# A change to a kernel

A Trainium2 kernel in raw Bass. Each change is traced through the code before it is run; then its result is given, and at the end why.

## The inputs

From the reference program:

~~~python
kernel_name = 'mk_seq_preln_d1_jaxref_r8_92be91'
_drawn_inputs = setup_inputs
def setup_inputs(seed: int=0):
    np.random.seed(seed)
    _w = jnp.asarray
    def _L0_attn_setup():
        import jax, jax.numpy as jnp
        import numpy as np
        B, L, D = (2, 256, 256)
        H, HK = (32, 8)
        HD = D // H
        W = 128
        key = jax.random.key(seed)
        ks = jax.random.split(key, 5)
        s = 1.0 / np.sqrt(D).astype(np.float32)
        return {'x': jax.random.normal(ks[0], (B, L, D), jnp.float32), 'wq': jax.random.normal(ks[1], (D, D), jnp.float32) * s, 'wk': jax.random.normal(ks[2], (D, HK * HD), jnp.float32) * s, 'wv': jax.random.normal(ks[3], (D, HK * HD), jnp.float32) * s, 'wo': jax.random.normal(ks[4], (D, D), jnp.float32) * s}
    _L0_attn_in = _L0_attn_setup()
    def _L0_ffn_setup():
        import jax, jax.numpy as jnp
        import numpy as np
        E, TOPK, H, I, NSH = (8, 2, 256, 640, 2)
        B, S = (2, 128)
        key = jax.random.key(seed)
        ks = jax.random.split(key, 8)
        sc = 0.02
        return {'x': jax.random.normal(ks[0], (B, S, H), dtype=jnp.float32), 'w_router': jax.random.normal(ks[1], (E, H), dtype=jnp.float32), 'wg': jax.random.normal(ks[2], (E, I, H), dtype=jnp.float32) * sc, 'wu': jax.random.normal(ks[3], (E, I, H), dtype=jnp.float32) * sc, 'wd': jax.random.normal(ks[4], (E, H, I), dtype=jnp.float32) * sc, 'sg': jax.random.normal(ks[5], (NSH, I, H), dtype=jnp.float32) * sc, 'su': jax.random.normal(ks[6], (NSH, I, H), dtype=jnp.float32) * sc, 'sd': jax.random.normal(ks[7], (NSH, H, I), dtype=jnp.float32) * sc}
    _L0_ffn_in = _L0_ffn_setup()
    _d = {'L0_attn_x': _L0_attn_in['x'], 'L0_attn_wq': _L0_attn_in['wq'], 'L0_attn_wk': _L0_attn_in['wk'], 'L0_attn_wv': _L0_attn_in['wv'], 'L0_attn_wo': _L0_attn_in['wo'], 'L0_ffn_w_router': _L0_ffn_in['w_router'], 'L0_ffn_wg': _L0_ffn_in['wg'], 'L0_ffn_wu': _L0_ffn_in['wu'], 'L0_ffn_wd': _L0_ffn_in['wd'], 'L0_ffn_sg': _L0_ffn_in['sg'], 'L0_ffn_su': _L0_ffn_in['su'], 'L0_ffn_sd': _L0_ffn_in['sd']}
    _x0 = _d['L0_attn_x']
    _d['L0_attn_x'] = jax.random.normal(jax.random.fold_in(jax.random.key(seed), 1), (2, 1024, 256), dtype=_x0.dtype)
    del _x0
    return _d
def setup_inputs(seed=0):
    import zlib
    import numpy as np
    out = dict(_drawn_inputs(seed))
    spreads = {}
    factors = {'L0_ffn_w_router': 3.41, 'L0_ffn_wg': 2.991, 'L0_ffn_wu': 2.963, 'L0_ffn_wd': 2.961}
    for name, (base, spread) in spreads.items():
        noise = np.random.default_rng([zlib.crc32(name.encode()), seed]).standard_normal(out[name].shape)
        drawn = base * np.exp(spread * noise) if base else spread * noise
        out[name] = jnp.asarray(drawn.astype(out[name].dtype))
    for name, factor in factors.items():
        out[name] = (out[name] * factor).astype(out[name].dtype)
    return out
~~~

## The kernel

This version passes the check below. Parts that the changes do not touch are left out, as marked.

~~~python
from contextlib import ExitStack
import numpy as np
import concourse.bass as bass
from concourse import mybir
P = 128
B, L, D = 2, 1024, 256
T = B * L
NT = T // P
H, KV, HD = 32, 8, 8
REP = H // KV
BAND = 128
E, TOPK, I, NSH = 8, 2, 640, 2
KD = D // P
KI = I // P
NC = 4
CT = T // NC
TPC = CT // P
NG = B * KV
EPS = 1e-5
MASKED = -10000000000.0
LEAST = -88.7
SCALE = 1.0 / float(np.sqrt(np.float32(HD)))
BOUNDED = 40.0
ROUNDING = 1.02
# ... lines 25 to 34 stand in the diff
assert KI * D == BW
WSLOTS = 4
PRODUCTS = ((0, 0), (0, 1), (1, 0))
UP_PRODUCTS = ((0, 0), (1, 0), (0, 1))
ALU = mybir.AluOpType
ACT = mybir.ActivationFunctionType
# ... lines 41 to 47 left out
QC, KT = L // 512, L // P
FIRST = 1
QP, QW = L // (2 * P), 2 * P
RING = 12
BUFS = 3
LAG = 3
def slot_of(e):
    return (e + 2) % WSLOTS
def tiles_of(a):
    masked = [2 * a, 2 * a - 1 if a else 2, 2 * a + 1]
    return masked + [kt for kt in range(KT) if kt not in masked]
UNIT = [(a, kt) for a in range(QP) for kt in tiles_of(a)]
UNITS = len(UNIT)
def source_of(a):
    return a * KT
def below_of(a):
    return a * KT + 1
def own_of(a):
    return a * KT + 2
# ... lines 67 to 92 left out
    order, at = [], [[] for _ in range(UNITS)]
# ... lines 94 to 104 left out
        at[j].sort(key=lambda v: (-v[0], order.index(v[1])))
    return {k: i for i, k in enumerate(order)}, at
VALUE_NO, VALUES_AT = value_order()
# ... lines 108 to 119 left out
def build(nc, x, wq, wk, wv, wo, wr, wexp, wsh, out):
    q_scr = nc.dram_tensor("q_scr", [PARTS, NG, HD, REP * L], BF16).ap()
    k_scr = nc.dram_tensor("k_scr", [PARTS, NG * HD, L], BF16).ap()
    shift_scr = nc.dram_tensor("shift_scr", [NG, SHIFT_ROWS, REP * KT, P], BF16).ap()
# ... lines 124 to 127 left out
    with ctx:
        def sb(name, shape, dt=F32):
            return ctx.enter_context(nc.sbuf_tensor(name, shape, dt))[tuple(slice(None) for _ in shape)]
        def sem(name):
            return ctx.enter_context(nc.semaphore(name))
        xres = sb("xres", [P, NT, D])
        ident = sb("ident", [P, P])
        stats = sb("stats", [P, TPC, 6])
        meanvar = sb("meanvar", [P, TPC, 2])
        rstd = sb("rstd", [P, TPC])
# ... lines 138 to 165 left out
        before = sb("before", [P, P], BF16)
# ... lines 167 to 186 left out
        def carve(n):
            a = arena[:, top[0]:top[0] + n]
            top[0] += n
            assert top[0] <= ARENA, top[0]
            return a
# ... lines 192 to 194 left out
        xn1 = carve(2 * TPC * D).rearrange("p (s t d) -> p s t d", s=2, d=D)
# ... lines 196 to 200 left out
        gkst = carve(L // 2).bitcast(BF16)
        top[0] = WSLOT
        xnc = carve(TPC * D).rearrange("p (t d) -> p t d", d=D)
# ... lines 204 to 206 left out
        assert top[0] <= ring_end
# ... lines 208 to 210 left out
        pos_hot = [xres[:, TPC:3 * TPC, :].rearrange("p t d -> p (t d)").rearrange("p (t q) -> p t q", t=NT),
# ... lines 212 to 217 left out
        wk_sb = carve(KD * KV * HD).rearrange("p (k n) -> p k n", k=KD)
        wv_sb = carve(KD * KV * HD).rearrange("p (k n) -> p k n", k=KD)
        after_w = top[0]
        bandmask = carve((2 * KT - 1) * P)
        maxjunk = carve(2 * L).rearrange("p (s k) -> p s k", s=2)
# ... lines 223 to 226 left out
        assert after_w <= top[0] <= 2 * WSLOT
        raw = at("raw", [P, 2, BW], F32, 2 * WSLOT + top[0])
        carve(2 * BW)
        assert top[0] <= after_masks
        top[0] = after_masks
        vaug = carve(NG * KT * 32).rearrange("p (g t c) -> p g t c", g=NG, t=KT)
        vst = carve(2 * KT * 32).rearrange("p (s t c) -> p s t c", s=2, t=KT)
        qst = carve(2 * REP // 2 * L // 2).bitcast(BF16).rearrange("p (s h q) -> p s h q", s=2, h=REP // 2)
        kst = carve(2 * L // 2).bitcast(BF16).rearrange("p (s k) -> p s k", s=2)
        rowmax = carve(REP * KT)
        headsum = carve(2 * 32 // 2).bitcast(BF16).rearrange("p (w c) -> p w c", w=2)
        squares = carve(2 * 3 * CT // 2).bitcast(BF16).rearrange("p (s m t) -> p s m t", s=2, m=3)
        norms = carve(NC)
# ... lines 240 to 246 stand in the diff
        assert top[0] <= ARENA - QC * 512
        top[0] = ARENA - QC * 512
        osb = carve(QC * 512).rearrange("p (s q) -> p s q", s=QC)
        xsb = xres[:, 0:2, :]
        x2_words = x2T[:, :, :, :].rearrange("p w k t -> p (w k t)")
        xsT = x2_words[:, 0:2 * 2 * D].rearrange("p (s w k t) -> p s w k t", s=2, w=2, k=KD)
# ... lines 253 to 257 left out
        ps = ctx.enter_context(nc.psum_tensor("ps", [P, 8, 512], F32))[:, :, :]
        w_in, const = sem("w_in"), sem("const")
        dve_step, pool_step = sem("dve_step"), sem("pool_step")
        a_xn, a_tp, a_xT, a_proj, a_v, a_vsb = (sem(n) for n in ("a_xn", "a_tp", "a_xT", "a_proj", "a_v", "a_vsb"))
        a_p0, a_rem, a_p1, a_p2 = (sem(n) for n in ("a_p0", "a_rem", "a_p1", "a_p2"))
        qk_stored = [sem("qk_stored0"), sem("qk_stored1")]
        shift_stored = sem("shift_stored")
        m_in, m_scores, m_free, m_t, m_shift = (sem(n) for n in ("m_in", "m_scores", "m_free", "m_t", "m_shift"))
        m_step = sem("m_step")
        st_in = [sem("st_in0"), sem("st_in1")]
        s_ready, s_free, masked, p_free, acc_free = (sem(n) for n in ("s_ready", "s_free", "masked", "p_free", "acc_free"))
        v_staged, merged, keep_ready = sem("v_staged"), sem("merged"), sem("keep_ready")
        o_stored = [sem("o_stored0"), sem("o_stored1")]
        c_in, c_oT, c_proj, c_xn, c_kept, c_tp = (sem(n) for n in ("c_in", "c_oT", "c_proj", "c_xn", "c_kept", "c_tp"))
        c_xT, c_xTc, c_lg, c_lsb = (sem(n) for n in ("c_xT", "c_xTc", "c_lg", "c_lsb"))
        r_exp, r_sel, r_rank, r_hot, r_table, r_tiles, r_index = (sem(n) for n in (
            "r_exp", "r_sel", "r_rank", "r_hot", "r_table", "r_tiles", "r_index"))
        w_raw, w_stored = [sem("w_raw0"), sem("w_raw1")], [sem("w_stored0"), sem("w_stored1")]
        w_hi, w_split, w_ready = sem("w_hi"), sem("w_split"), sem("w_ready")
        w_loaded = [sem(f"w_loaded{n}") for n in range(WSLOTS)]
        c_xlo, s_hi, s_split, e_xlo, e_hThi, r_pos, r_pos_hot, r_place = (sem(n) for n in (
            "c_xlo", "s_hi", "s_split", "e_xlo", "e_hThi", "r_pos", "r_pos_hot", "r_place"))
        s_gu, s_act, s_hid, s_down, s_out = (sem(n) for n in ("s_gu", "s_act", "s_hid", "s_down", "s_out"))
        e_in = [sem("e_in0"), sem("e_in1")]
        e_tx, e_xT, e_gu, e_act, e_hid, e_th, e_hT, e_mm, e_y = (sem(n) for n in (
            "e_tx", "e_xT", "e_gu", "e_act", "e_hid", "e_th", "e_hT", "e_mm", "e_y"))
        row_out = [sem(f"row_out{c}") for c in range(NC)]
        e_added = [sem("e_added0"), sem("e_added1")]
        y_free, now_ix = sem("y_free"), sem("now_ix")
# ... lines 287 to 300 stand in the diff
        QK_STORE = 16 * 3
        STACK_IN = 16 * 2 * PARTS
        PAIR_IN = 2 * (STACK_IN + 16)
        block = ctx.enter_context(nc.Block())
        def wait_apart(eng, what, value):
            eng.wait_ge(what, value)
            eng.sem_inc(apart, 1)
        def layernorm(eng, src, dst, base, n0, xn_done, round_):
            n = n0
            for t in range(TPC):
                nc.vector.bn_stats(stats[:, t, :], src(t)).then_inc(dve_step, 1)
                n += 1
            for t in range(TPC):
                wait_apart(eng, dve_step, base + n0 + t + 1)
                nc.vector.bn_aggr(meanvar[:, t, :], stats[:, t, :]).then_inc(dve_step, 1)
                n += 1
            eng.wait_ge(dve_step, base + n)
            nc.vector.tensor_scalar(rstd[:, :], meanvar[:, :, 1], EPS, None, ALU.add).then_inc(ln_var, 1)
            eng.wait_ge(ln_sd, round_)
            nc.vector.reciprocal(rstd[:, :], rstd[:, :]).then_inc(dve_step, 1)
            n += 1
            eng.wait_ge(dve_step, base + n)
            for t in range(TPC):
                last = nc.vector.tensor_scalar(dst(t), src(t), meanvar[:, t, 0:1], rstd[:, t:t + 1],
                                               ALU.subtract, ALU.mult)
                if t < TPC - 1:
                    last.then_inc(dve_step, 1)
                    n += 1
            last.then_inc(xn_done, 1)
            return n
        LEAST_PAIRS = TOPK * T // P // 2
        def for_pairs(eng, ahead, body):
            pairs = eng.value_load(last_pairs[0:1, 0:1], min_val=LEAST_PAIRS - 2, max_val=NTILE // 2 - 2)
            with eng.Fori(0, LEAST_PAIRS - ahead) as i:
                body(i)
            with eng.Fori(LEAST_PAIRS - ahead, NTILE // 2 - ahead) as i:
                with eng.If(pairs > i + (ahead - 2)):
                    body(i)
            return pairs
        q_rows = q_scr.rearrange("a n d (h l) -> a (n d h) l", l=L)
        def store_parts(eng, c):
            b, qc = divmod(c, QC)
            for m in range(3):
                eng.wait_ge(a_p2, c * 3 + m + 1)
                r0, r = (b * (H * HD) + m * P, P) if m < 2 else (b * (KV * HD), KV * HD)
                rows = (q_rows if m < 2 else k_scr)[:, r0:r0 + r, qc * CT:(qc + 1) * CT]
                eng.dma_start(rows.rearrange("a r t -> r a t"), parts[0:r, qc, m, :, :]).then_inc(qk_stored[qc], 16)
        @block.sync
        def _(sp):
            def load_rows(eng, t0, t1, c):
                eng.dma_start(xres[:, t0:t1, :], x[t0 * P:t1 * P, :].rearrange("(t p) d -> p t d", p=P)) \
                    .then_inc(x_in[c], 16)
            load_rows(sp, 0, TPC // 2, 0)
            for one in (*qk_stored, m_scores, shift_stored, *o_stored, c_proj, c_kept, m_shift, s_hid, s_out, e_xT,
                        e_hid, e_hT, e_y, e_xlo, e_mm, *w_stored, a_vsb, a_normax, c_lsb):
                sp.sem_inc(one, FIRST)
            sp.sem_inc(w_split, 2)
            for c in range(1, NC):
                load_rows(sp, c * TPC, (c + 1) * TPC, c)
            sp.wait_ge(zero_ready, 1)
            for n in range(2):
                sp.dma_start(shift_scr[n * 8:(n + 1) * 8].rearrange("n a r q -> (n a r) q")
                             .rearrange("(p x) q -> p (x q)", p=P),
                             zero.bitcast(BF16)[:, 0:512]).then_inc(shift_stored, 16)
            def load_all_products(n):
                for r in range(PARTS):
                    sp.dma_start(gqst[r * 24:(r + 1) * 24, :, :],
                                 q_scr[:, ds(n, 1)].rearrange("a o d x -> (o d) a x")).then_inc(m_in, 16)
                    sp.dma_start(gkst[r * 24:(r + 1) * 24, :],
                                 k_scr[r, ds(n * HD, HD), :].unsqueeze(1).to_broadcast([HD, PARTS, L])) \
# ... lines 371 to 377 stand in the diff
                            .then_inc(st_in[s], 16)
                        sp.dma_start(kst[r0:r0 + m * HD, s, :],
                                     k_scr[r, ds(n * HD, HD), :].unsqueeze(1).to_broadcast([HD, m, L])) \
                            .then_inc(st_in[s], 16)
                        r0 += m * HD
            for c in range(NC - 1):
                store_parts(sp, c)
                if c == QC - 1:
                    for n in range(QC):
                        sp.wait_ge(qk_stored[n], QK_STORE + FIRST)
                    sp.wait_ge(const, N_CONST)
                    for n in range(2):
                        load_stack(n, n)
# ... lines 391 to 397 stand in the diff
            sp.wait_ge(u_flag, 1)
            with sp.If(sp.value_load(flag[0:1, 0:1], min_val=0, max_val=1) > 0):
                for qc in range(QC):
                    sp.wait_ge(qk_stored[qc], B * QK_STORE + FIRST)
                with sp.Fori(0, NG) as n:
                    sp.wait_ge(m_scores, n * (REP * KT) + FIRST)
                    load_all_products(n)
                    sp.wait_ge(m_shift, n + 1 + FIRST)
                    sp.dma_start(shift_scr[ds(n, 1)].rearrange("o a r q -> r (o a) q"), shift[0:REP * KT, :, :]) \
# ... lines 407 to 425 stand in the diff
            def store_acc(n, qc):
                sp.wait_ge(acc_free, n * QC + (2 + qc + 1))
                for h in range(REP):
                    sp.dma_start(o_scr[qc, ds(n, 1), h, :, :].rearrange("o r t -> (o r) t"),
                                 osb[32 * h:32 * h + 2 * HD, qc, :]).then_inc(o_stored[qc], 16)
# ... lines 431 to 458 left out
            for qc in range(QC):
                sp.wait_ge(qk_stored[qc], B * QK_STORE + FIRST)
# ... lines 461 to 466 left out
            def load_sums(c):
                b, qc = divmod(c, QC)
                for k in range(KD):
                    for part, dst in ((0, numer), (1, denom)):
                        n0 = b * KV + k * (KV // 2)
                        sp.dma_start(dst[:, k, :], o_scr[qc, n0:n0 + KV // 2, :, part * HD:(part + 1) * HD, :]
                                     .rearrange("n h d t -> (n h) d t")).then_inc(c_in, 16)
            sp.wait_ge(o_stored[0], 16 * REP * KV + FIRST)
            load_sums(0)
            group_io(NG - 1, 1, False, False, False)
            for c in range(1, NC):
                b, qc = divmod(c, QC)
                sp.wait_ge(o_stored[qc], 16 * REP * KV * (b + 1) + FIRST)
# ... lines 480 to 482 left out
            for qc in range(QC):
                sp.wait_ge(o_stored[qc], 16 * REP * NG + FIRST)
# ... lines 485 to 494 left out
            def store_rows(c):
                sp.wait_ge(s_out, c * TPC + TPC + FIRST)
                sp.dma_start(out[c * CT:(c + 1) * CT, :].rearrange("(t p) d -> p t d", p=P),
                             xres[:, c * TPC:(c + 1) * TPC, :]).then_inc(row_out[c], 16)
            for c in range(NC - 1):
                store_rows(c)
            sp.wait_ge(c_lsb, NC + FIRST)
            sp.wait_ge(c_kept, 16 * NC + FIRST)
# ... lines 503 to 510 left out
            for e in range(WSLOTS, E):
                tiles = sp.value_load(tile_end[0:1, e - WSLOTS:e - WSLOTS + 1], min_val=0, max_val=NTILE)
                sp.wait_ge(e_mm, tiles + FIRST)
# ... lines 514 to 518 left out
        def _(pool):
# ... lines 520 to 525 left out
            nc.gpsimd.affine_select(out=ident[:, :], in_=ident[:, :], compare_op=ALU.not_equal, fill=1.0, base=0,
                                    pattern=[[-1, P]], channel_multiplier=1).then_inc(ident_ready, 1)
            nc.gpsimd.memset(zero[:, :], 0.0).then_inc(zero_ready, 1)
            pool.wait_ge(zero_ready, 1)
# ... lines 530 to 532 left out
            for w, rows in enumerate((REP * HD, HD)):
                step(nc.gpsimd.affine_select(out=headsum[:, w, :], in_=headsum[:, w, :], compare_op=ALU.is_ge, fill=0.0,
                                             base=0, pattern=[[-rows, 32]], channel_multiplier=1))
                nc.gpsimd.affine_select(out=headsum[:, w, :], in_=headsum[:, w, :], compare_op=ALU.is_ge, fill=0.0,
                                        base=rows - 1, pattern=[[rows, 32]], channel_multiplier=-1) \
                    .then_inc(first_const, 1)
            nc.gpsimd.memset(ones_row[:, :], 1.0).then_inc(const, 1)
            step(nc.gpsimd.memset(before[:, :], 1.0))
            nc.gpsimd.affine_select(out=before[:, :], in_=before[:, :], compare_op=ALU.is_gt, fill=0.0, base=0,
                                    pattern=[[1, P]], channel_multiplier=-1).then_inc(const, 1)
            nc.gpsimd.memset(onesb[:, :], 1.0).then_inc(const, 1)
            nc.gpsimd.iota(steps[:, :], [[1, NTILE]], base=0, channel_multiplier=0,
                           allow_small_or_imprecise_dtypes=True).then_inc(const, 1)
            nc.gpsimd.memset(tile_first[:, :], 1.0).then_inc(const, 1)
            nc.gpsimd.iota(adds_before[:, :].rearrange("p (i a) -> p i a", a=2), [[16, NTILE // 2], [16, 2]], base=0,
                           channel_multiplier=0, allow_small_or_imprecise_dtypes=True).then_inc(const, 1)
            nc.gpsimd.iota(row_no[:, :], [[0, NTILE]], base=0, channel_multiplier=1,
                           allow_small_or_imprecise_dtypes=True).then_inc(const, 1)
            nc.gpsimd.iota(column[:, :], [[1, P]], base=0, channel_multiplier=0,
                           allow_small_or_imprecise_dtypes=True).then_inc(const, 1)
            nc.gpsimd.iota(token_less_T[:, :], [[P, NT]], base=-T, channel_multiplier=1,
                           allow_small_or_imprecise_dtypes=True).then_inc(const, 1)
            nc.gpsimd.iota(tile_starts[:, :], [[P, NTILE + 1]], base=0, channel_multiplier=0,
                           allow_small_or_imprecise_dtypes=True).then_inc(const, 1)
            for p in range(2):
                pool.wait_ge(e_added[p], 16)
            nc.gpsimd.iota(prio[:, :, :], [[0, NT], [-1, E]], base=E, channel_multiplier=0,
                           allow_small_or_imprecise_dtypes=True).then_inc(const, 1)
# ... lines 561 to 566 stand in the diff
                                         base=(KT - 1) * P, pattern=[[-1, wide]], channel_multiplier=1))
            nc.gpsimd.affine_select(out=bandmask[:, :], in_=bandmask[:, :], compare_op=ALU.is_ge, fill=0.0,
                                    base=BAND - (KT - 1) * P, pattern=[[1, wide]], channel_multiplier=-1) \
                .then_inc(band_ready, 1)
            for keep, own in ((keep_own, True), (keep_below, False)):
                step(nc.gpsimd.memset(keep[:, :], 1.0))
# ... lines 573 to 575 left out
            def keep_part(dst, src, own):
                nc.gpsimd.affine_select(
                    out=dst, in_=src, compare_op=ALU.is_ge if own else ALU.is_gt, fill=0.0, base=0,
                    pattern=[[0, REP], [-1 if own else 1, P]], channel_multiplier=1 if own else -1).then_inc(masked, 1)
# ... lines 580 to 612 left out
            def add(j, i, p, n):
# ... lines 614 to 617 left out
                nc.gpsimd.indirect_dma_start(
                    out=out, in_=ysb[:, p, :], in_offset=None, compute_op=ALU.add,
# ... lines 620 to 623 left out
            pool.wait_ge(c_kept, 16 * NC + FIRST)
# ... lines 625 to 632 left out
            for c in range(NC):
                pool.wait_ge(row_out[c], 16)
            def pair_rows(i):
                for p in range(2):
# ... lines 637 to 639 left out
                    add(j, i, p, i * 4 + (p * 2 + 6))
            pairs = for_pairs(pool, 2, pair_rows)
            for j in range(4):
                add(pairs * 2 + j, pairs + j // 2, j % 2, pairs * 4 + (j + 5))
        @block.scalar
        def _(act):
            act.sem_inc(s_free, BUFS)
            def root(n):
                act.wait_ge(ln_var, n)
                nc.scalar.activation(rstd[:, :], rstd[:, :], ACT.Sqrt).then_inc(ln_sd, 1)
            def xT1_out(c):
# ... lines 651 to 667 stand in the diff
                act.dma_start(dst, w.rearrange("(k p) n -> p k n", p=P)).then_inc(w_in, 16)
            root(1)
# ... lines 670 to 680 stand in the diff
            act.wait_ge(const, N_CONST)
# ... lines 682 to 689 stand in the diff
                    back, v = tenant_before(k, SLOT)
                    act.wait_ge(p_free, n * UNITS + (UNITS * (1 - back) + VALUE_NO[v] + 1))
                    act.wait_ge(s_ready, n * UNITS + (k + 1))
                    score = ps[:, 2 * BUF[k]:2 * BUF[k] + 2, :]
                    if k in BY_BANK:
                        for bank in range(2):
# ... lines 696 to 710 left out
            def x2_out(c):
                act.wait_ge(c_tp, c + 1)
                for k in range(KD):
                    nc.scalar.copy(x2T[:, 0, k, ds(c * CT, CT)], ps[:, 6 + k, :]).then_inc(c_xT, 1)
                act.dma_start(xn_scr[ds(c * CT, CT), :].rearrange("(t p) d -> p t d", p=P), xnc).then_inc(c_kept, 16)
            def shared(c):
                for q in range(STEPS):
# ... lines 718 to 722 left out
                    nc.scalar.copy(hsh[:, q % HR, 0, :], hsf[:, q % 2, :]).then_inc(s_hi, 1)
                    for ahead in turned(step, 5):
                        root(ahead + (NC + 1))
                    for ahead in turned(step, 7):
                        x2_out(ahead)
                    if step == EXP_STEP:
                        act.wait_ge(c_lsb, NC + FIRST)
                        nc.scalar.activation(rt[:, 0, :, :], logits[:, :, :], ACT.Exp, scale=-1.0).then_inc(r_exp, 1)
            root(NC + 1)
            x2_out(0)
            for c in range(NC):
                shared(c)
            def xT_out(j, p):
                act.wait_ge(e_tx, j + 1)
                nc.scalar.copy(xsT[:, p, 0], ps[:, 7, 0:D].rearrange("p (k t) -> p k t", k=KD)).then_inc(e_xT, 1)
            def hT_out(j, p):
                act.wait_ge(e_th, j + 1)
                nc.scalar.copy(hidT[:, p, 0].rearrange("p k t -> p (k t)"),
# ... lines 741 to 757 left out
            gate(j + 1, 1)
            hT_out(j + 1, 1)
        @block.vector
        def _(dve):
            dve.sem_inc(m_free, 2)
            dve.sem_inc(a_p1, 3)
# ... lines 764 to 797 stand in the diff
            nc.vector.reduce_max(norm[0:96, :], norms[0:96, :], AX).then_inc(u_norm, 1)
            dve.wait_ge(u_row, 1)
            nc.vector.reduce_max(norm_row[0:1, 0:1], ps[0:1, 7, 0:64], AX)
            nc.vector.reduce_max(norm_row[0:1, 1:2], ps[0:1, 7, 64:96], AX).then_inc(u_step, 1)
            dve.wait_ge(u_step, 1)
            nc.vector.tensor_tensor(norm_row[0:1, 2:3], norm_row[0:1, 0:1], norm_row[0:1, 1:2], ALU.mult) \
                .then_inc(u_step, 1)
            dve.wait_ge(u_step, 2)
            nc.vector.tensor_scalar(norm_row[0:1, 2:3], norm_row[0:1, 2:3], SCALE * SCALE * ROUNDING, 1e30,
                                    ALU.mult, ALU.min).then_inc(u_top, 1)
            dve.wait_ge(u_root, 1)
            nc.vector.tensor_scalar(norm_row[0:1, 4:5], norm_row[0:1, 3:4], BOUNDED, None, ALU.is_le).then_inc(u_step, 1)
            dve.wait_ge(u_step, 3)
            nc.vector.tensor_scalar(flag[0:1, :], norm_row[0:1, 4:5], -1.0, 1.0, ALU.mult, ALU.add).then_inc(u_flag, 1)
            nc.vector.scalar_tensor_tensor(out=norm_row[0:1, 5:6], in0=norm_row[0:1, 3:4], scalar=-1.0 / SCALE,
# ... lines 813 to 822 stand in the diff
                dve.wait_ge(band_ready, 1)
                with dve.Fori(0, NG) as g:
                    for q in range(REP * KT):
                        wait_apart(dve, m_scores, g * (REP * KT) + (q + 1) + FIRST)
                        w0 = (KT - 1 - q % KT) * P
                        nc.vector.tensor_tensor_reduce(
                            out=maxjunk[:, q % 2, :], in0=ps[:, 2 * (q % 2):2 * (q % 2) + 2, :].rearrange("p b n -> p (b n)"),
                            in1=bandmask[:, w0:w0 + L], scale=1.0, scalar=-3.0e38, op0=ALU.add, op1=ALU.max,
                            accum_out=rowmax[:, q:q + 1]).then_inc(m_free, 1)
                    dve.wait_ge(m_t, g + 1)
                    dve.wait_ge(shift_stored, g * 16 + (32 + FIRST))
                    nc.vector.tensor_scalar(shift[0:REP * KT, 0, :], ps[0:REP * KT, 7, 0:P], -1.0, None, ALU.mult) \
                        .then_inc(m_step, 1)
                    dve.wait_ge(m_step, g + 1)
                    nc.vector.scalar_tensor_tensor(out=shift[0:REP * KT, 1, :], in0=ps[0:REP * KT, 7, 0:P], scalar=-1.0,
                                                   in1=shift[0:REP * KT, 0, :], op0=ALU.mult, op1=ALU.subtract) \
                        .then_inc(m_shift, 1)
            def stage_values(g, s):
                nc.vector.tensor_copy(vst[:, s, :, :], vaug[:, ds(g, 1), :, :].rearrange("p o t c -> p (o t) c")) \
                    .then_inc(v_staged, 1)
            def acc_out(g, qc):
                dve.wait_ge(p_free, g * UNITS + (UNITS + (qc + 1) * (UNITS // QC)))
                dve.wait_ge(o_stored[qc], g * (16 * REP) + FIRST)
                nc.vector.tensor_copy(osb[:, qc, :], ps[:, 6 + qc, :]).then_inc(acc_free, 1)
# ... lines 847 to 850 left out
            def merge(into, source, right, keep, banks):
                heads = 2 * (banks.stop - banks.start)
                nc.vector.copy_predicated(half_of(into, right, banks),
                                          keep[:, :].bitcast(I32).unsqueeze(1).to_broadcast([P, heads, P]),
# ... lines 855 to 866 left out
            def split(n, p, into, stored):
# ... lines 868 to 872 left out
                nc.vector.tensor_tensor(lo, raw[:, p, :], hi.bitcast(F32), ALU.subtract).then_inc(w_split, 1)
# ... lines 874 to 909 left out
            def invert(c, i):
# ... lines 911 to 913 left out
                nc.vector.reciprocal(denom[:, :, i * n:(i + 1) * n], denom[:, :, i * n:(i + 1) * n]).then_inc(dve_step, 1)
            def normalize(c):
                dve.wait_ge(dve_step, c * C_DVE + (first_base + INVERT))
                nc.vector.tensor_tensor(numer, numer, denom, ALU.mult).then_inc(c_oT, 1)
            def new_rows(c):
                n = INVERT
                for t in range(TPC):
                    dve.wait_ge(c_proj, c * 2 + (t // 2 + 1 + FIRST))
                    nc.vector.tensor_tensor(x_rows(c, t), x_rows(c, t), ps[:, 6 + t // 2, t % 2 * D:(t % 2 + 1) * D],
                                            ALU.add).then_inc(dve_step, 1)
                    n += 1
                dve.wait_ge(dve_step, c * C_DVE + (first_base + n))
# ... lines 926 to 929 left out
            def xT_copy(c):
                dve.wait_ge(c_tp, c + 1)
                dve.wait_ge(c_xT, c * KD + KD)
                nc.vector.tensor_tensor(x2T[:, 1, :, ds(c * CT, CT)], ps[:, 6:8, :],
                                        x2T[:, 0, :, ds(c * CT, CT)].bitcast(F32), ALU.subtract).then_inc(c_xlo, 1)
# ... lines 935 to 954 left out
            def shared(c, between):
                for q in range(STEPS):
# ... lines 957 to 961 left out
                    nc.vector.tensor_tensor(hsh[:, q % HR, 1, :], hsf[:, q % 2, :], hsh[:, q % HR, 0, :].bitcast(F32),
                                            ALU.subtract).then_inc(s_split, 1)
# ... lines 964 to 968 left out
                for t in range(TPC):
                    nc.vector.tensor_tensor(x_rows(c, t), x_rows(c, t), ps[:, 4 + t // 2, t % 2 * D:(t % 2 + 1) * D],
                                            ALU.add).then_inc(s_out, 1)
# ... lines 972 to 986 left out
            def link(ins):
                count[0] += 1
                ins.then_inc(dve_step, 1)
                dve.wait_ge(dve_step, count[0])
# ... lines 991 to 1049 left out
            def place():
                rank = ps[:, 6, 0:NT * E].rearrange("p (t e) -> p t e", t=NT)
                link(nc.vector.tensor_tensor(pre, pre, first_slot.unsqueeze(1).to_broadcast([P, NT, E]), ALU.add))
                nc.vector.tensor_tensor(pre, pre, rank, ALU.add).then_inc(r_place, 1)
# ... lines 1054 to 1057 left out
            def tiles_first():
# ... lines 1059 to 1062 left out
                nc.vector.scalar_tensor_tensor(out=tile_after[:, :], in0=tile_first[:, :], scalar=16.0, in1=adds_before[:, :],
                                               op0=ALU.mult, op1=ALU.add).then_inc(r_tiles, 1)
                link(nc.vector.tensor_scalar(tile_ef[:, :], tile_ef[:, :], float(E - 1), None, ALU.min))
                nc.vector.tensor_scalar(tile_need[:, :], tile_ef[:, :], 1.0, None, ALU.add).then_inc(r_tiles, 1)
# ... lines 1067 to 1069 left out
                nc.vector.tensor_scalar(last_pairs[:, :], pair_f, -2.0, None, ALU.add).then_inc(r_tiles, 1)
            def tiles_last():
# ... lines 1072 to 1076 left out
                nc.vector.tensor_scalar(tile_slot[:, :], slot_f[:, :], 2.0, None, ALU.add).then_inc(r_tiles, 1)
# ... lines 1078 to 1088 left out
            def slot_values(k):
# ... lines 1090 to 1092 left out
                nc.vector.tensor_tensor(hot[:, :, 1, :], hot[:, :, 1, :], over_tiles(w, NTILE), ALU.mult).then_inc(r_hot, 1)
            def place_rows(k):
# ... lines 1095 to 1097 left out
                else:
                    dve.wait_ge(c_kept, 16 * NC + FIRST)
# ... lines 1100 to 1103 left out
            def slot_table():
# ... lines 1105 to 1109 left out
                nc.vector.tensor_scalar(slot_to[:, :], slot_f[:, :], float(T), None, ALU.add).then_inc(r_index, 1)
                nc.vector.tensor_scalar(slot_from[:, :], ps[:, 6, 0:NTILE], float(T), None, ALU.add).then_inc(r_index, 1)
# ... lines 1112 to 1149 left out
            def xT_low(j, p):
                dve.wait_ge(e_xT, j + 1 + FIRST)
                nc.vector.tensor_tensor(xsT[:, p, 1], ps[:, 7, 0:D].rearrange("p (k t) -> p k t", k=KD),
                                        xsT[:, p, 0].bitcast(F32), ALU.subtract).then_inc(e_xlo, 1)
# ... lines 1154 to 1159 left out
            def y_out(j, p):
                dve.wait_ge(e_mm, j + 1 + FIRST)
                wait_apart(dve, y_free, j + 1)
                nc.vector.tensor_scalar(ysb[:, p, :], ps[:, 6, 0:D], slot_w[:, ds(j, 1)], None, ALU.mult).then_inc(e_y, 1)
# ... lines 1164 to 1181 left out
        def _(pe):
            def transpose_x(c):
                pe.wait_ge(a_xn, c + 1)
# ... lines 1185 to 1192 left out
            pe.wait_ge(ident_ready, 1)
            idle_turns(7, 44)
            transpose_x(0)
            pe.wait_ge(first_const, N_FIRST)
            pe.wait_ge(w_in, 16 * 5)
            for c in range(NC):
                pe.wait_ge(a_xT, c * KD + KD)
                for m in range(3):
                    w = wq_sb[:, :, m * P:(m + 1) * P] if m < 2 else wk_sb
                    r = P if m < 2 else KV * HD
# ... lines 1203 to 1207 left out
                if c + 1 < NC:
                    transpose_x(c + 1)
                pe.wait_ge(a_vsb, c + FIRST)
                for t in range(TPC):
# ... lines 1212 to 1214 left out
                last.then_inc(a_v, 1)
                pe.wait_ge(a_normax, c + FIRST)
                pe.wait_ge(a_sq, c * 3 + 3)
                for m in range(3):
                    last = nc.tensor.matmul(ps[32 * m:32 * m + 32, 6, :], headsum[:, m // 2, :],
                                            squares[:, c % QC, m, :], start=True, stop=True)
                last.then_inc(a_norm, 1)
            pe.wait_ge(u_norm, 1)
            nc.tensor.transpose(ps[0:1, 7, 0:96], norm[0:96, :], ident[0:96, 0:96]).then_inc(u_row, 1)
            pe.wait_ge(u_flag, 2)
            pe.wait_ge(const, N_CONST)
            nc.tensor.matmul(ps[:, 7, 128:129], ones_row[0:1, :], norm_row[0:1, 5:6], start=True, stop=True) \
# ... lines 1227 to 1233 stand in the diff
                        for qt in range(KT):
                            q = h * KT + qt
                            pe.wait_ge(m_free, n * (REP * KT) + (q + 1))
                            for half in range(2):
                                last = nc.tensor.matmul(ps[:, 2 * (q % 2) + half, :], gqst[0:ROWS, h, qt * P:(qt + 1) * P],
                                                        gkst[0:ROWS, half * 512:(half + 1) * 512], start=True, stop=True)
                            last.then_inc(m_scores, 1)
                    pe.wait_ge(m_free, n * (REP * KT) + (REP * KT + 2))
                    pe.wait_ge(m_shift, n + FIRST)
                    nc.tensor.transpose(ps[0:REP * KT, 7, 0:P], rowmax[:, :], ident[:, :]).then_inc(m_t, 1)
                pe.wait_ge(m_shift, NG + FIRST)
            def scores(n, s, turn, k):
# ... lines 1246 to 1254 left out
                for half in range(2):
                    r0 = half * HALF
                    last = nc.tensor.matmul(ps[:, 2 * BUF[k] + half, :], kst[r0:r0 + HALF, s, kt * P:(kt + 1) * P],
                                            qst[r0:r0 + HALF, s, :, a * QW:(a + 1) * QW], start=True, stop=True)
                last.then_inc(s_ready, 1)
            def values(n, s, k):
                a, kt = UNIT[k]
                qc, no = a // 2, VALUE_NO[k]
# ... lines 1263 to 1268 left out
                if no % (UNITS // QC) == 0:
                    pe.wait_ge(acc_free, n * QC + (qc + 1))
                for h in range(REP):
                    last = nc.tensor.matmul(ps[32 * h:32 * h + 32, 6 + qc, a % 2 * QW:(a % 2 + 1) * QW], vst[:, s, kt, :],
                                            prob[:, SLOT[k], h, :], start=(no % KT == 0), stop=(no % KT == KT - 1))
                last.then_inc(p_free, 1)
            def turn_of(n, s, turn, j, before, after):
                ahead = j + LAG
                if ahead < UNITS:
                    scores(n, s, turn, ahead)
                elif after:
                    scores(n + 1, 1 - s, turn + s, ahead - UNITS)
# ... lines 1281 to 1283 left out
                    elif before:
                        values(n - 1, 1 - s, k)
            SPILL = 1 + max(j for j in range(UNITS) if any(back for back, _ in VALUES_AT[j]))
            def group(n, s, turn):
                for j in range(SPILL, UNITS):
# ... lines 1289 to 1299 stand in the diff
            group(NG - 2, 0, NG // 2 - 1)
            for j in range(SPILL, UNITS):
                turn_of(NG - 1, 1, NG // 2 - 1, j, True, False)
            for j in range(SPILL):
                for back, k in VALUES_AT[j]:
                    if back:
                        values(NG - 1, 1, k)
            pe.wait_ge(acc_free, 2 + NG * QC - 1)
            def project(c):
                pe.wait_ge(c_oT, c + 1)
                pe.wait_ge(c_lsb, c + FIRST)
                for t in range(TPC):
                    if c == 0 and t == TPC // 2:
                        pe.wait_ge(acc_free, 2 + NG * QC)
# ... lines 1314 to 1319 left out
            def transpose_rows(c):
                pe.wait_ge(c_xn, c + 1)
                for k in range(KD):
                    for t in range(TPC):
# ... lines 1324 to 1326 left out
            def router(c):
                pe.wait_ge(c_xTc, c + 1)
                for t in range(TPC):
# ... lines 1330 to 1360 left out
            def shared_down(c, q):
                if q == 0:
                    pe.wait_ge(s_out, c * TPC + FIRST)
# ... lines 1364 to 1376 left out
            def routed_xT(j, p, half):
                pe.wait_ge(e_in[p], half * 16 + 16)
# ... lines 1379 to 1465 left out
            pe.wait_ge(s_out, NC * TPC + FIRST)
# ... lines 1467 to 1498 left out
~~~

## The check

Each version is built for the chip and then run in the instruction-level simulator with its race detector on. The run must end, and the outputs must be finite and agree with the reference within bounds. A version can fail by a data race, a semaphore race, a deadlock, NaN or inf, wrong values, a read of memory that it has not written, or a refusal by the build. The simulator fills memory that was never written with NaN and refuses most reads of bytes that still belong to an earlier tile. The race detector takes semaphore waits and drains, with what follows from them, as order. Queue order serves between TensorE's matmuls and transposes, except in the row-tile case below; on another engine it does not order a compute instruction's write after an earlier compute instruction's read, whatever the distance. It also counts as data races, when nothing orders them, two engines on one PSUM bank and 32-partition quadrant, reads included; two matmuls from different row tiles of one tiling mode into one bank and quadrant; and two Pool instructions in which different Q7 cores both read or both write the same 16 partitions, the cores being counted from each operand's start partition. A wait on an engine's compute instruction covers its earlier compute instructions. Most reads of SBUF or PSUM bytes last written under another tensor's name are refused, padding included.

## Change 1, to the kernel above

~~~diff
--- before.py
+++ after.py
@@ -25,10 +25,12 @@
 PARTS = 3
 ROWS = PARTS * PARTS * HD
 SHIFT_ROWS = 2
+FIRST_PART = 1 + SHIFT_ROWS
+TWO_ONES = 1.0 + 0x3F80 / 2.0 ** 23
 PARTNERS = (3, 2, 2)
 PAIR_ROWS = HD * sum(PARTNERS)
 HALF = P // 2
-assert PAIR_ROWS + SHIFT_ROWS <= HALF
+assert PAIR_ROWS + FIRST_PART <= HALF
 NTILE = TOPK * T // P + E
 NSLOT = NTILE * P
 BLOCKS, BW = KD + 1, 2 * I
@@ -240,7 +242,6 @@
         norm = carve(1)
         norm_row = carve(6)
         flag = carve(1).bitcast(I32)
-        shift_fill = carve(512 // 2).bitcast(BF16)
         ones_row = carve(P)
         shift = carve(SHIFT_ROWS * P // 2).bitcast(BF16).rearrange("p (a q) -> p a q", a=SHIFT_ROWS)
         zero = carve(D)
@@ -287,14 +288,15 @@
         shift_low, shift_high = sem("shift_low"), sem("shift_high")
         apart = sem("apart")
         ln_var, ln_sd = sem("ln_var"), sem("ln_sd")
-        first_const, zero_ready, ident_ready, vaug_ready = sem("first_const"), sem("zero_ready"), sem("ident_ready"), sem("vaug_ready")
+        first_const, zero_ready, ident_ready, vaug_ready, qst_zero = (sem(n) for n in (
+            "first_const", "zero_ready", "ident_ready", "vaug_ready", "qst_zero"))
         x_in = [sem(f"x_in{c}") for c in range(NC)]
-        a_sq, a_norm, u_norm, u_top, u_root, u_row, u_bias, u_flag = (sem(n) for n in (
-            "a_sq", "a_norm", "u_norm", "u_top", "u_root", "u_row", "u_bias", "u_flag"))
+        a_sq, a_norm, u_norm, u_top, u_root, u_row, u_flag = (sem(n) for n in (
+            "a_sq", "a_norm", "u_norm", "u_top", "u_root", "u_row", "u_flag"))
         u_shift, u_step, a_normax = sem("u_shift"), sem("u_step"), sem("a_normax")
         band_ready = sem("band_ready")
         N_FIRST = 3
-        N_CONST = 13
+        N_CONST = 14
         A_LN = 2 * TPC + 1 + TPC - 1
         A_DVE = A_LN
         C_DVE = 4 + TPC + 2 * TPC + 1 + TPC - 1
@@ -371,7 +373,7 @@
                         .then_inc(m_in, 16)
             def load_stack(n, s):
                 for half in range(2):
-                    x0, r0 = half * (REP // 2 * L), half * HALF + SHIFT_ROWS
+                    x0, r0 = half * (REP // 2 * L), half * HALF + FIRST_PART
                     for r, m in enumerate(PARTNERS):
                         sp.dma_start(qst[r0:r0 + m * HD, s, :, :],
                                      q_scr[0:m, ds(n, 1), :, x0:x0 + REP // 2 * L].rearrange("a o d x -> (o d) a x")) \
@@ -391,7 +393,7 @@
             sp.wait_ge(shift_stored, 32 + FIRST)
             def load_shift(n, s):
                 for half in range(2):
-                    r0, n0 = half * HALF, half * (REP // 2 * KT)
+                    r0, n0 = half * HALF + 1, half * (REP // 2 * KT)
                     sp.dma_start(qst[r0:r0 + SHIFT_ROWS, s, :, :],
                                  shift_scr[ds(n, 1), :, n0:n0 + REP // 2 * KT, :]
                                  .rearrange("o a (h t) q -> (o a) h (t q)", h=REP // 2)).then_inc(st_in[s], 16)
@@ -407,19 +409,11 @@
                         .then_inc(shift_stored, 16)
                 sp.wait_ge(shift_stored, 32 + 16 * NG + FIRST)
                 sp.wait_ge(m_scores, NG * REP * KT + FIRST)
-                sp.wait_ge(shift_low, 2)
-                sp.wait_ge(shift_high, 2)
                 load_shift(0, 0)
                 load_shift(1, 1)
             with sp.Else():
                 for s in range(2):
-                    sp.wait_ge(shift_low, s + 1)
-                    sp.wait_ge(shift_high, s + 1)
                     sp.sem_inc(st_in[s], 32)
-                sp.wait_ge(u_bias, 1)
-                sp.dma_start(shift_scr[:, 0].rearrange("n r q -> n (r q)").rearrange("n (y x) -> n y x", x=512),
-                             shift_fill).then_inc(shift_stored, 16)
-                sp.wait_ge(shift_stored, 48 + FIRST)
             def load_pair(n, s):
                 load_stack(n, s)
                 load_shift(n, s)
@@ -561,6 +555,9 @@
             pool.wait_ge(a_xn, 2)
             step(nc.gpsimd.memset(vaug[:, :, :, :], 0.0))
             nc.gpsimd.memset(vaug[:, :, :, HD:2 * HD], 1.0).then_inc(vaug_ready, 1)
+            pool.wait_ge(qst_zero, 1)
+            for half in range(2):
+                nc.gpsimd.memset(qst[half * HALF:half * HALF + 1, :, :, :].bitcast(F32), TWO_ONES).then_inc(const, 1)
             wide = (2 * KT - 1) * P
             step(nc.gpsimd.memset(bandmask[:, :], MASKED))
             step(nc.gpsimd.affine_select(out=bandmask[:, :], in_=bandmask[:, :], compare_op=ALU.is_gt, fill=0.0,
@@ -651,17 +648,25 @@
                 act.wait_ge(a_tp, c + 1)
                 for k in range(KD):
                     nc.scalar.copy(x1T[:, c % 2, k, :], ps[:, k, :]).then_inc(a_xT, 1)
-            def first_parts(c):
+            def first_parts(c, between):
                 qc = c % QC
                 act.wait_ge(qk_stored[qc], c // QC * QK_STORE + FIRST)
                 for m in range(3):
                     r = P if m < 2 else KV * HD
                     act.wait_ge(a_proj, c * 3 + m + 1)
                     nc.scalar.copy(parts[0:r, qc, m, 0, :], ps[0:r, 2 + m, :]).then_inc(a_p0, 1)
+                    if m == 2:
+                        between()
                     act.wait_ge(a_p0, c * 3 + m + 1)
                     nc.scalar.activation(squares[0:r, qc, m, :], parts[0:r, qc, m, 0, :], ACT.Square).then_inc(a_sq, 1)
                     act.wait_ge(a_rem, c * 3 + m + 1)
                     nc.scalar.copy(parts[0:r, qc, m, 1, :], rem[0:r, qc, m, :]).then_inc(a_p1, 1)
+            def values_out(c):
+                b, qc = divmod(c, QC)
+                act.wait_ge(vaug_ready, 1)
+                act.wait_ge(a_v, c + 1)
+                nc.scalar.copy(vaug[:, b * KV:(b + 1) * KV, qc * TPC:(qc + 1) * TPC, 0:HD],
+                               ps[:, 5, 0:TPC * KV * HD].rearrange("p (t g d) -> p g t d", t=TPC, g=KV)).then_inc(a_vsb, 1)
             act.dma_start(xres[:, TPC // 2:TPC, :], x[TPC // 2 * P:TPC * P, :].rearrange("(t p) d -> p t d", p=P)) \
                 .then_inc(x_in[0], 16)
             for dst, w in ((wq_sb, wq), (wk_sb, wk), (wv_sb, wv), (wo_sb, wo), (wr_sb, wr)):
@@ -670,11 +675,10 @@
             xT1_out(0)
             root(2)
             for c in range(NC):
-                first_parts(c)
-                if c + 1 < NC:
-                    xT1_out(c + 1)
+                first_parts(c, (lambda: xT1_out(c + 1)) if c + 1 < NC else (lambda: None))
                 if c + 2 < NC:
                     root(c + 3)
+                values_out(c)
             store_parts(act, NC - 1)
             act.wait_ge(u_top, 1)
             nc.scalar.activation(norm_row[0:1, 3:4], norm_row[0:1, 2:3], ACT.Sqrt).then_inc(u_root, 1)
@@ -682,8 +686,8 @@
             nc.scalar.activation(exp_of_one[0:1, :], ones_row[0:1, 0:1], ACT.Exp)
             act.wait_ge(u_shift, 1)
             for s in range(2):
-                nc.scalar.copy(qst[HALF:HALF + 1, s, :, :].rearrange("p h q -> p (h q)"),
-                               ps[HALF:HALF + 1, 7, 128:129].to_broadcast([1, REP // 2 * L])).then_inc(shift_high, 1)
+                nc.scalar.copy(kst[HALF:HALF + 1, s, :], ps[HALF:HALF + 1, 7, 128:129].to_broadcast([1, L])) \
+                    .then_inc(shift_high, 1)
             act.sem_inc(p_free, UNITS)
             for n in range(NG):
                 for k in EXP_NO:
@@ -764,34 +768,52 @@
             dve.sem_inc(acc_free, 2)
             dve.sem_inc(y_free, 1)
             nc.vector.memset(squares[KV * HD:P, :, 2, :], 0.0).then_inc(first_const, 1)
-            nc.vector.memset(qst[:, :, :, :].bitcast(F32), 0.0).then_inc(const, 1)
+            nc.vector.memset(qst[:, :, :, :].bitcast(F32), 0.0).then_inc(qst_zero, 1)
             nc.vector.memset(kst[:, :, :], 1.0).then_inc(const, 1)
-            def norm1(c):
-                dve.wait_ge(x_in[c], 16 if c else 32)
-                layernorm(dve, lambda t: xres[:, c * TPC + t, :], lambda t: xn1[:, c % 2, t, :], c * A_LN, 0, a_xn, c + 1)
-            def last_parts(c):
-                b, qc = divmod(c, QC)
+            def rows_of(c, t):
+                return xres[:, c * TPC + t, :]
+            def row_stats(c, tiles):
+                if 0 in tiles:
+                    dve.wait_ge(x_in[c], 16 if c else 32)
+                for t in tiles:
+                    nc.vector.bn_stats(stats[:, t, :], rows_of(c, t)).then_inc(dve_step, 1)
+            def row_variances(c):
+                for t in range(TPC):
+                    wait_apart(dve, dve_step, c * A_LN + t + 1)
+                    nc.vector.bn_aggr(meanvar[:, t, :], stats[:, t, :]).then_inc(dve_step, 1)
+                dve.wait_ge(dve_step, c * A_LN + 2 * TPC)
+                nc.vector.tensor_scalar(rstd[:, :], meanvar[:, :, 1], EPS, None, ALU.add).then_inc(ln_var, 1)
+            def rows_out(c):
+                dve.wait_ge(ln_sd, c + 1)
+                nc.vector.reciprocal(rstd[:, :], rstd[:, :]).then_inc(dve_step, 1)
+                dve.wait_ge(dve_step, c * A_LN + 2 * TPC + 1)
+                for t in range(TPC):
+                    nc.vector.tensor_scalar(xn1[:, c % 2, t, :], rows_of(c, t), meanvar[:, t, 0:1], rstd[:, t:t + 1],
+                                            ALU.subtract, ALU.mult).then_inc(a_xn if t == TPC - 1 else dve_step, 1)
+            def last_parts(c, ahead):
+                qc = c % QC
                 for m in range(3):
                     r = P if m < 2 else KV * HD
                     dve.wait_ge(a_p0, c * 3 + m + 1)
                     nc.vector.tensor_tensor(rem[0:r, qc, m, :], ps[0:r, 2 + m, :], parts[0:r, qc, m, 0, :],
                                             ALU.subtract).then_inc(a_rem, 1)
+                    if ahead and m < 2:
+                        row_stats(c + 2, range(m * TPC // 2, (m + 1) * TPC // 2))
+                    if ahead and m == 2:
+                        row_variances(c + 2)
                     dve.wait_ge(a_p1, c * 3 + (m + 1 + 3))
                     nc.vector.tensor_tensor(parts[0:r, qc, m, 2, :], rem[0:r, qc, m, :], parts[0:r, qc, m, 1, :],
                                             ALU.subtract).then_inc(a_p2, 1)
-                dve.wait_ge(vaug_ready, 1)
-                dve.wait_ge(a_v, c + 1)
-                nc.vector.tensor_copy(vaug[:, b * KV:(b + 1) * KV, qc * TPC:(qc + 1) * TPC, 0:HD],
-                                      ps[:, 5, 0:TPC * KV * HD].rearrange("p (t g d) -> p g t d", t=TPC, g=KV)) \
-                    .then_inc(a_vsb, 1)
+                if ahead:
+                    rows_out(c + 2)
                 dve.wait_ge(a_norm, c + 1)
                 nc.vector.reduce_max(norms[0:96, c:c + 1], ps[0:96, 6, :], AX).then_inc(a_normax, 1)
-            norm1(0)
-            norm1(1)
+            for c in range(2):
+                row_stats(c, range(TPC))
+                row_variances(c)
+                rows_out(c)
             for c in range(NC):
-                last_parts(c)
-                if c + 2 < NC:
-                    norm1(c + 2)
+                last_parts(c, c + 2 < NC)
             dve.wait_ge(a_p2, NC * 3)
             dve.wait_ge(a_normax, NC + FIRST)
             dve.wait_ge(const, N_CONST)
@@ -813,10 +835,7 @@
                                            in1=norm_row[0:1, 4:5], op0=ALU.mult, op1=ALU.mult).then_inc(u_flag, 1)
             dve.wait_ge(u_shift, 1)
             for s in range(2):
-                nc.vector.tensor_copy(qst[0:1, s, :, :].rearrange("p h q -> p (h q)"),
-                                      ps[0:1, 7, 128:129].to_broadcast([1, REP // 2 * L])).then_inc(shift_low, 1)
-            dve.wait_ge(shift_high, 2)
-            nc.vector.tensor_copy(shift_fill, ps[:, 7, 128:129].to_broadcast([P, 512])).then_inc(u_bias, 1)
+                nc.vector.tensor_copy(kst[0:1, s, :], ps[0:1, 7, 128:129].to_broadcast([1, L])).then_inc(shift_low, 1)
             base = NC * A_DVE
             dve.wait_ge(u_flag, 2)
             with dve.If(dve.value_load(flag[0:1, 0:1], min_val=0, max_val=1) > 0):
@@ -1227,7 +1246,8 @@
                 .then_inc(u_shift, 1)
             pe.wait_ge(a_p2, NC * 3)
             with pe.If(pe.value_load(flag[0:1, 0:1], min_val=0, max_val=1) > 0):
-                pe.wait_ge(u_bias, 1)
+                pe.wait_ge(shift_low, 2)
+                pe.wait_ge(shift_high, 2)
                 with pe.Fori(0, NG) as n:
                     pe.wait_ge(m_in, n * STACK_IN + STACK_IN)
                     for h in range(REP):
@@ -1289,11 +1309,14 @@
                     turn_of(n, s, turn, j, True, True)
                 for j in range(SPILL):
                     turn_of(n + 1, 1 - s, turn + s, j, True, True)
+            pe.wait_ge(shift_low, 1)
+            pe.wait_ge(shift_high, 1)
             for k in range(LAG):
                 scores(0, 0, 0, k)
             for j in range(SPILL):
                 turn_of(0, 0, 0, j, False, True)
-            pe.wait_ge(u_bias, 1)
+            pe.wait_ge(shift_low, 2)
+            pe.wait_ge(shift_high, 2)
             with pe.Fori(0, NG // 2 - 1) as it:
                 group(it * 2, 0, it)
                 group(it * 2 + 1, 1, it)
~~~

### Trace

1. Hunks in order.
- Constants: `FIRST_PART` = 3, `TWO_ONES`; the assert reads 56 + 3 = 59 <= 64.
- `shift_fill` is dropped; later carves move down 256 words.
- Semaphores: `qst_zero` added, `u_bias` removed, `N_CONST` 13 to 14.
- `load_stack`: rows start at `half*64 + 3`; `load_shift` at `half*64 + 1`.
- SP If/Else: waits on `shift_low`, `shift_high`, `u_bias` and the `shift_fill` DMA into `shift_scr` go.
- Pool: two memsets of `qst` rows 0 and 64, counted on `const`.
- ACT: `between()` inside `first_parts`; `values_out` (bank 5 to `vaug`, `a_vsb`) moves from DVE; bank 7 is broadcast into `kst` row 64.
- DVE: the `qst` memset counts on `qst_zero`; the first layernorm is split in three and interleaved with `last_parts`; bank 7 is broadcast into `kst` row 0.
- PE: `u_bias` waits become `shift_low`/`shift_high` waits.

2. Count of `const`. Pool increments printed: `ones_row`, `before`, `onesb`, `steps`, `tile_first`, `adds_before`, `row_no`, `column`, `token_less_T`, `tile_starts`, `prio` = 11. Before, DVE added 2: 13. Now DVE adds 1 (`kst`) and Pool 2 more: 14, equal to `N_CONST`. Every printed wait is for the full count, so no subset of increments meets it.

3. Row layout per half. Row 0: `qst` = 1, `kst` = global shift. Rows 1-2: `qst` = group shift or zero, `kst` = 1 from the memset. Rows 3-58: parts. Rows 59-63: zero times one. `TWO_ONES` = 1 + 0x3F80/2^23 has the fp32 bits 0x3F803F80, two bf16 ones, exact. On the unbounded path `norm_row[5] = -root/SCALE * (root <= BOUNDED)` is 0, so row 0 adds nothing. On the bounded path `shift_scr` keeps the zero fill, and SP passes `wait_ge(shift_stored, 32 + FIRST)` before any `load_shift`; groups 0 and 1 use the zeros of the DVE memset. The sum per score equals the old one: bf16(shift) times 1.

4. Can the Pool memsets collide? They follow `pool.wait_ge(qst_zero, 1)`, which orders them after the DVE zero fill. They write an F32 view of SBUF, partitions 0 and 64. The check counts cores from each operand's start partition, so each write falls to core 0 of its operand, on disjoint 16-partition groups; neighbours write `vaug` and `bandmask` from partition 0 with the usual mapping, where partitions 64-79 belong to core 4. Is the row-64 memset (core 0 counted from its start) against the `vaug` ones memset or the `bandmask` memset (core 4 on those partitions) a race of "different Q7 cores both write the same 16 partitions"? No wait stands between the row-64 memset and `step(nc.gpsimd.memset(bandmask...))`, whose wait comes after it. The Trainium skill, "GPSIMD Engine Reference", says consecutive Pool instructions are no barrier between cores. The bytes differ (`qst` against `bandmask`, `vaug`), and the rule as stated does not say whether the bytes must overlap. This stays an open risk.

5. `dve_step` counts, TPC = 4, `A_LN` = 12. Per chunk: 4 `bn_stats`, 4 `bn_aggr`, 1 reciprocal, 3 outputs = 12. Order: chunk 0 gives 1-12, chunk 1 gives 13-24. `last_parts(0)`: stats of chunk 2 give 25,26 (m=0) and 27,28 (m=1); `row_variances(2)` waits 24+t+1 = 25..28, then 32; `rows_out(2)` waits 33. Chunk 3: 37-40, 44, 45, ending 48 = `NC * A_DVE`. All agree with `base`.

6. Reuse on DVE. `bn_stats` of chunk 2 rewrites `stats` read by chunk 1's `bn_aggr`, closed by `wait_ge(dve_step, 20)`. `bn_aggr` of chunk c rewrites `meanvar`, read by the outputs of chunk c-1; the wait on a later DVE `bn_stats` covers those earlier instructions. The `rstd` add follows the wait at 2*TPC; the reciprocal follows `ln_sd`. Chunk 3 repeats this with 37 onward.

7. `xn1` slot 0 is rewritten by `rows_out(2)` after `transpose_x(0)` read it. DVE has waited `a_p0` >= 1, which follows `a_proj` 1, a PE matmul later than those transposes. For `rows_out(3)`, `a_p0` >= 4 follows chunk 1's projection, after `transpose_x(1)`. Both are ordered.

8. Deadlock? ACT, c=0, m=2: copy (`a_p0` 3), `xT1_out(1)` waits `a_tp` 2, which needs `a_xn` 2, given in the DVE prologue after `root(2)`. Then `a_rem` 3, `a_p1`, `root(3)` waits `ln_var` 3, issued by DVE between `a_rem` 3 and its `a_p1` wait. DVE `rows_out(2)` gets `ln_sd` 3. `values_out(0)` waits `a_v` 1; PE needs only `a_vsb` >= FIRST. DVE waits `a_norm` 1, needing `a_sq` 3. For c=1, `xT1_out(2)` needs `a_xn` 3, given in `last_parts(0)`; PE reaches `transpose_x(2)` after `a_normax` >= 1 and chunk 1's projections, whose waits are left out. For c=3 `a_vsb` >= 4 comes from `values_out(2)`. Pool's `wait_ge(a_xn, 2)` precedes `vaug_ready`, independent of it. No cycle shows.

9. `x1T` slot (c+1)%2 is now written slightly earlier. Its readers are chunk c-1's projection and value matmuls; ACT has waited `a_proj` 3c+3 and `a_tp` c+2, later PE instructions. Banks 0-1 are read by ACT alone. Bank 5: ACT reads after `a_v`, PE rewrites after `a_vsb`. `vaug` is written after `vaug_ready`; the copy has three free dims, fp32 PSUM to SBUF.

10. `vaug` reader `stage_values` on DVE is no longer on the writer's engine. DVE waits `u_shift` 1, from a PE matmul after `u_flag` 2, after `u_root`, an ACT instruction later than `values_out(3)`. The chain covers all four copies.

11. `kst` rows 0 and 64. DVE writes after `wait_ge(const, N_CONST)`, ACT likewise, so both follow the memset. Bank 7 reads are in quadrants 0 and 2; the Trainium skill, "PSUM — Partial Sum Buffer", allows different quadrants together. SP DMAs into `kst` touch rows 3-58 of each half only. PE reads slot 0 after both counts reach 1, slot 1 after 2. Does `turn_of(0,0,0,j)` reach slot 1 early? Only if j+3 >= UNITS = 32, and j < SPILL; the passing code placed its `u_bias` wait at the same point, while slot 1's shift then hung on `st_in[1]`. SPILL would need to exceed 29, and it counts only the carried-over turns; `value_order` is left out. The `m_t` transpose into bank 7 follows the waits for 2.

12. Removed SP waits. `load_shift` writes `qst` rows 1-2, touched before only by the zero memset; SP waited `const` 14, whose Pool memsets follow `qst_zero`. The Else `sem_inc(st_in[s], 32)` follows `u_flag` 1 and the `load_stack` DMAs; the PE total is unchanged. PE reads rows 0 and 64 after its `const` wait. Later writers of bank 7 come after the waits for 2. Else-path `shift_stored` stays 33, and no printed wait there asks more.

13. Weighing. Counts, orders and values close. The open risk is the row-64 Pool memset under the Q7 rule of step 4, on bytes no neighbouring Pool instruction touches; against the DVE fill it is closed by `pool.wait_ge(qst_zero, 1)`, against readers by the `const` waits. The forecast is a pass, with a data race as the likeliest failure.

Verdict before the run: it passes the check (chance of passing: 72 in 100).

### Result

The version failed with a data race.

~~~text
RaceCondition: Serialization hazard (Pool instruction with Q7 core 4 writing SBUF partitions 64-79 then Pool instruction with Q7 core 0 writing SBUF partitions 64-79): the earlier instruction is Pool instruction #29 and engine Pool is only synchronized with Pool instructions through #28 when the current instruction issues; two Q7 cores both reading, or both writing, the same 16 SBUF partitions at the same time can corrupt data and hang the Pool engine (seen on trn2 hardware). Make the Pool engine wait for the earlier instruction's completion before it issues the current one.
Earlier instruction:
I-822 :  PL Memset wait:S[pool_step]>=6 out=[dt.float32@arena_50_set+17032:[[29952, 128], [32, 128], [1, 8]]] mode=Const constant=1065353216  update:S[vaug_ready]++1
Current instruction:
I-825 :  PL Memset out=[dt.float32@arena_50_set+1938560:[[29952, 1], [1, 2048]]] mode=Const constant=1065369472  update:S[const]++1
~~~

## Trying a fix

Step 4's open risk is the fault: I-822 (#29) is the `vaug` ones memset, core 4 on partitions 64-79, and I-825 the row-64 `qst` memset, core 0. The repair must supply waits on both sides, since the `bandmask` memset behind I-825 repeats the slip.

~~~diff
--- before.py
+++ after.py
@@ -557,6 +557,8 @@
             nc.gpsimd.memset(vaug[:, :, :, HD:2 * HD], 1.0).then_inc(vaug_ready, 1)
             pool.wait_ge(qst_zero, 1)
+            pool.wait_ge(vaug_ready, 1)
             for half in range(2):
                 nc.gpsimd.memset(qst[half * HALF:half * HALF + 1, :, :, :].bitcast(F32), TWO_ONES).then_inc(const, 1)
+            pool.wait_ge(const, N_CONST)
             wide = (2 * KT - 1) * P
             step(nc.gpsimd.memset(bandmask[:, :], MASKED))
~~~

The wait on `vaug_ready` covers #29 before either `qst` memset issues. The wait on `const` for 14 covers the row-64 memset before `bandmask`; its 13 Pool increments precede it, and the remaining one, the DVE `kst` memset, waits for nothing later on Pool, so no cycle arises. No count or space changes. What remains is a second fault, hidden so far, in the interleaved layernorm or the moved shift rows; the trace's orders there recount well, so a pass is likely. Chance of passing: 82 in 100.

The patched version passed the check.

The run confirms that the completion wait on `vaug_ready` removes the reported pair; the wait on `const` was not tested alone, and the patched version was not run on a chip. The patch cures the fault and keeps the whole change. It orders a little more than needed: the row-0 memset, core 0 like its neighbours there, also waits for the `vaug` ones memset. The wait for VectorE's `kst` memset adds no order, since that memset comes before the VectorE instruction that `pool.wait_ge(a_xn, 2)` already waits for. That the wait for 14 covers the row-64 memset assumes that no left-out line increments `const`; the 13 printed increments of the passing kernel match its `N_CONST`.

## Why change 1 failed

The rule comes from the check: two Pool instructions may not both write, or both read, the same 16 partitions from different Q7 cores, counted from each operand's start partition, when nothing orders them. Shared bytes are not required.

In the original kernel the `vaug` and `bandmask` memsets were neighbours, both from partition 0, so the cores matched without a wait.

The failing run was in the simulator, so it does not show what this pair would do on a chip; the message reports corruption and hangs from such overlaps on trn2.

The trace in hindsight. Step 4 named the instructions and the cores, then stopped: "the rule as stated does not say whether the bytes must overlap. This stays an open risk." It left room for distinct bytes to excuse the pair. The check words this rule in partitions and lists it in addition to ordinary data races, which already cover shared bytes.

Step 4 spelled out the missing wait only towards `bandmask`. The printed code shows the same gap backwards: the `vaug` ones memset is not wrapped in `step(...)`; it increments `vaug_ready`, and no Pool wait on that semaphore stands before the `qst` memsets. The patched version puts a wait on each side.

Step 13 was right that `pool.wait_ge(qst_zero, 1)` orders the memset after the VectorE fill and that the `const` waits order its readers, but neither orders Pool against Pool. It named no line that closed the Q7 risk and weighed it by the bytes, which no neighbour touches, so the forecast of a pass rested on the wrong test. The counts of steps 2 and 5 (14, 48) recount correctly.

To carry over. When a change adds a Pool compute instruction, count the Q7 cores from the start partition of each of its operands, and do the same for the Pool instructions before and after it. Where different cores both read or both write the same 16 partitions, look for a wait on Pool between the two that covers the earlier instruction, through its own semaphore or that of a later Pool compute instruction, or for an explicit drain of Pool, even if the tensors differ.
